# A change to a kernel

A Trainium2 kernel in raw Bass. Each change is traced through the code before it is run; then its result is given, and at the end why.

## The inputs

From the reference program:

~~~python
kernel_name = 'mk_gnn_preln_d4_gnn_r8_6fb394'
~~~

The reference program's inputs, by name, type and shape:

~~~text
x: float32 [6250, 96]
src: int32 [200000]
dst: int32 [200000]
edge_attr_32: float32 [200000, 32]
L0_gnn_W1_l: float32 [96, 96]
L0_gnn_b1: float32 [96]
L0_gnn_W1_r: float32 [96, 96]
L0_gnn_W2_l: float32 [96, 96]
L0_gnn_b2: float32 [96]
L0_gnn_W2_r: float32 [96, 96]
L1_gnn_W_self: float32 [96, 96]
L1_gnn_W_neigh: float32 [96, 96]
L1_gnn_b: float32 [96]
L2_gnn_W1_msg: float32 [96, 96]
L2_gnn_W1_edge: float32 [32, 96]
L2_gnn_W1_root: float32 [96, 96]
L2_gnn_b1: float32 [96]
L2_gnn_W2_msg: float32 [96, 96]
L2_gnn_W2_edge: float32 [32, 96]
L2_gnn_W2_root: float32 [96, 96]
L2_gnn_b2: float32 [96]
L3_gnn_W1: float32 [96, 96]
L3_gnn_b1: float32 [96]
L3_gnn_W2: float32 [96, 96]
L3_gnn_b2: float32 [96]
L3_gnn_gn1_w: float32 [96]
L3_gnn_gn1_b: float32 [96]
L3_gnn_gn1_a: float32 [96]
L3_gnn_gn2_w: float32 [96]
L3_gnn_gn2_b: float32 [96]
L3_gnn_gn2_a: float32 [96]
~~~

## The kernel

This version passes the check below. Parts that the changes do not touch are left out, as marked.

~~~python
from contextlib import ExitStack
import concourse.bass as bass
from concourse import mybir
P = 128
N, E, D, DE = 6250, 200000, 96, 32
TILES = -(-N // P)
NPAD = TILES * P
GROUP = 7
GROUPS = TILES // GROUP
HALF = 16
STEP = 2 * HALF
STEPS = -(-E // (P * STEP))
SLOTS = STEPS * STEP
TAIL = E - (P - 1) * SLOTS
MAIN, REST = 112, 15
QUAD = P // DE
BIG = 3.4028235e38
PAD_NODE = 8191
SRC_BITS = 13
WIN = 8
WINDOWS = NPAD // WIN
ROW = 32
ROWS = P * SLOTS // ROW
WIN_TILES = 3
WIN_ROWS = WIN_TILES * P // ROW
WIN_GROUP = 112
WIN_GROUPS = WINDOWS // WIN_GROUP
WIN_BLOCKS = TILES // WIN_GROUPS
QUARTER = 4
HOT_ROWS = QUARTER * WIN_TILES
CELLS = WIN * TILES
MAX_COUNT = 16.0
A_BUFS = 4
PARTS = 3
EPS = 1e-5
WEIGHTS = ["L0_gnn_W1_l", "L0_gnn_W1_r", "L0_gnn_W2_l", "L0_gnn_W2_r", "L1_gnn_W_self",
           "L1_gnn_W_neigh", "L2_gnn_W1_msg", "L2_gnn_W1_root", "L2_gnn_W2_msg",
           "L2_gnn_W2_root", "L3_gnn_W1", "L3_gnn_W2"]
BIASES = {"L0_gnn_W1_l": "L0_gnn_b1", "L0_gnn_W2_l": "L0_gnn_b2", "L1_gnn_W_self": "L1_gnn_b",
          "L2_gnn_W1_root": "L2_gnn_b1", "L2_gnn_W2_root": "L2_gnn_b2",
          "L3_gnn_W1": "L3_gnn_b1", "L3_gnn_W2": "L3_gnn_b2"}
NORMS = ["L3_gnn_gn1_w", "L3_gnn_gn1_b", "L3_gnn_gn1_a", "L3_gnn_gn2_w", "L3_gnn_gn2_b",
         "L3_gnn_gn2_a"]
STAGES = [
    ("setup",),
    ("norm",),
    ("edges", "h", "sum", "mean"),
    ("project", [("agg", "L0_gnn_W1_l"), ("h", "L0_gnn_W1_r")], "relu", "h2"),
    ("edges", "h2", "sum", "mean"),
    ("project", [("agg", "L0_gnn_W2_l"), ("h2", "L0_gnn_W2_r")], "add", "x"),
    ("norm",),
    ("edges", "h", "sum", "mean"),
    ("project", [("h", "L1_gnn_W_self"), ("agg", "L1_gnn_W_neigh")], "add", "x"),
    ("norm",),
    ("project", [("h", "L2_gnn_W1_msg")], "copy", "agg"),
    ("edges", "agg", "max", "some"),
    ("project", [("h", "L2_gnn_W1_root")], "leaky", "h2"),
    ("project", [("h2", "L2_gnn_W2_msg")], "copy", "agg"),
    ("edges", "agg", "max", "some"),
    ("project", [("h2", "L2_gnn_W2_root")], "leaky_add", "x"),
    ("norm",),
    ("edges", "h", "sum", "some"),
    ("project", [("agg", "L3_gnn_W1")], "copy", "agg2"),
    ("graphnorm", 0, "h", "h2"),
    ("edges", "h2", "sum", "some"),
    ("project", [("agg", "L3_gnn_W2")], "copy", "agg2"),
    ("graphnorm", 1, "h2", "x"),
]
def numbered():
    seen = {}
    for i, s in enumerate(STAGES):
        yield i, seen.get(s[0], 0), s
        seen[s[0]] = seen.get(s[0], 0) + 1
PASSES = [s for s in STAGES if s[0] == "edges"]
LOADS = 2 + len(WEIGHTS) + len(BIASES) + 2 * QUAD + len(NORMS)
class Chain:
    def __init__(self, engine, sem):
        self.engine, self.sem, self.n, self.reg, self.per = engine, sem, 0, None, 0
    def __call__(self, ins):
        self.n += 1
        ins.then_inc(self.sem, 1)
        self.engine.wait_ge(self.sem, self.n if self.reg is None else self.reg * self.per + self.n)
    def enter(self, reg, per, first=0):
        self.reg, self.per, self.at, self.first = reg, per, self.n, first
        self.n -= first * per
    def leave(self, trips):
        assert self.n == self.at + self.per - self.first * self.per
        self.n, self.reg = self.at + self.per * trips, None
def place(k):
    how = PASSES[k][2]
    return how, sum(s[2] == how for s in PASSES[:k])
def build(nc, a, out):
    f32, bf16, i32, f8 = mybir.dt.float32, mybir.dt.bfloat16, mybir.dt.int32, mybir.dt.float8e4
    ALU = mybir.AluOpType
    ACT = mybir.ActivationFunctionType
    AX = mybir.AxisListType
    with ExitStack() as ctx:
        def sb(name, shape, dt=f32):
            return ctx.enter_context(nc.sbuf_tensor(name, shape, dt))
        def sem(name):
            return ctx.enter_context(nc.semaphore(name))
        table = nc.dram_tensor("table", (NPAD, D), f32, kind="Internal").ap()
        running = nc.dram_tensor("running", (P * SLOTS, D), f32, kind="Internal").ap()
        keys = nc.dram_tensor("keys", (ROWS, ROW), i32, kind="Internal").ap()
        sample_rows = nc.dram_tensor("sample_rows", (P, SLOTS // ROW), f32, kind="Internal").ap()
        starts = nc.dram_tensor("starts", (NPAD + 1,), f32, kind="Internal").ap()
        adjacency = nc.dram_tensor("adjacency", (TILES, P, TILES * P // 2), bf16, kind="Internal").ap()
        edge_tail = nc.dram_tensor("edge_tail", (SLOTS, DE), f32, kind="Internal").ap()
        x = sb("x_sb", [P, TILES, D])
        h = sb("h_sb", [P, TILES, D])
        h2 = sb("h2_sb", [P, TILES, D])
        agg = sb("agg_sb", [P, TILES, D])
        tmp = sb("tmp_sb", [P, TILES, D])
        node_tile = {"x": x, "h": h, "h2": h2, "agg": agg, "agg2": tmp}
# ... lines 115 to 119 left out
        EDGE_WORDS, BLOCK_WORDS = 2 * HALF * (2 * D + DE), TILES * P // 4
# ... lines 121 to 125 left out
        parts = edge_buf[:, 0:TILES * PARTS * D // 2].bitcast(bf16).rearrange("p (t k f) -> p t k f", k=PARTS, f=D)
# ... lines 127 to 134 left out
        ident = sb("ident", [P, P])
# ... lines 136 to 188 left out
        end_i = sb("end_i", [P, TILES], i32)
        some = sb("some", [P, TILES])
        mean_scale = sb("mean_scale", [P, TILES])
        stat = sb("stat", [P, 2, TILES])
        prev_i = sb("prev_i", [P, 1], i32)
        col = sb("col", [P, 8])
        first_i = sb("first_i", [P, 1], i32)
# ... lines 196 to 198 left out
        w_all = sb("w_all", [D + 1, len(WEIGHTS), D])
        w_edge = sb("w_edge", [P, 2, QUAD, D])
        norm_p = sb("norm_p", [P, len(NORMS), D])
        node_stage = sb("node_stage", [P, 2, GROUP, D])
        nodeT = sb("nodeT", [D + 1, 2, GROUP, P])
        g_sum = sb("g_sum", [P, D])
        g_a = sb("g_a", [P, D])
        g_b = sb("g_b", [P, D])
        g_c = sb("g_c", [P, D])
        ps = ctx.enter_context(nc.psum_tensor("ps", [P, 8, 512], f32))
        ps_nodeT = [ps[0:D, 2 * i:2 * i + 2, :].rearrange("p b (t n) -> p (b t) n", n=P)[:, 0:GROUP, :]
                    for i in range(2)]
        ps_out = ps[:, 4:6, :].rearrange("p b (t n) -> p (b t) n", n=P)[:, 0:GROUP, 0:D]
        ps_outw = ps[:, 4:6, :].rearrange("p b (t n) -> p (b t) n", n=P)
        ps_eaT = [ps[:, i, :].rearrange("p (q n) -> p q n", n=P) for i in range(2)]
        ps_edge = ps[:, 2:6, 0:QUAD * D]
        ps_dec = ps[:, 0:2 * WIN_TILES, CELLS:CELLS + WIN_GROUP].rearrange("p (v k) n -> p v k n", v=2)
        ps_cells = ps[:, :, 0:CELLS].rearrange("p (b w) c -> p b w c", b=2)
        ps_bad = ps[:, 7, 0:1]
        ps_firsts = ps[:, 6, 0:P]
        ps_lastT = ps[0:D, 7, 0:P]
        ps_carry = ps[:, 7, 128:128 + D]
# ... lines 221 to 238 left out
        drained = sem("drained")
        std_in = sem("std_in")
        std_out = sem("std_out")
        sum_in = sem("sum_in")
        sum_out = sem("sum_out")
        def edge_set(name, passes):
            return dict(
                steps=sem(f"{name}_steps"),
                table_stored=sem(f"{name}_table_stored"),
                idx_ready=[sem(f"{name}_idx_ready{i}") for i in range(2)],
                gathered=[[sem(f"{name}_gathered{n}_{i}") for i in range(2)] for n in range(passes)],
                scanned=[sem(f"{name}_scanned{i}") for i in range(2)],
                stored=[sem(f"{name}_stored{i}") for i in range(2)],
                lastT_ready=sem(f"{name}_lastT_ready"),
                chain_ready=sem(f"{name}_chain_ready"),
                carry_ready=sem(f"{name}_carry_ready"),
                row_gathered=sem(f"{name}_row_gathered"),
                row_fixed=sem(f"{name}_row_fixed"),
                row_stored=sem(f"{name}_row_stored"),
                agg_gathered=sem(f"{name}_agg_gathered"))
        sets = {"sum": edge_set("sum", 5), "max": edge_set("max", 2)}
        ea_loaded = [sem(f"ea_loaded{i}") for i in range(2)]
        ea_turned = [sem(f"ea_turned{i}") for i in range(2)]
        eaT_ready = [sem(f"eaT_ready{i}") for i in range(2)]
        edge_ready = [sem(f"edge_ready{i}") for i in range(2)]
        edge_used = sem("edge_used")
        keys_made = sem("keys_made")
        keys_stored = sem("keys_stored")
        firsts_wide = sem("firsts_wide")
        firsts_turned = sem("firsts_turned")
# ... lines 269 to 284 left out
        bad_summed = sem("bad_summed")
        ok_ready = sem("ok_ready")
        dense_steps = sem("dense_steps")
        parts_ready = sem("parts_ready")
        a_loaded = [sem(f"a_loaded{i}") for i in range(A_BUFS)]
        a_used = [sem(f"a_used{i}") for i in range(A_BUFS)]
        acc_used = sem("acc_used")
        out_stored = sem("out_stored")
        marks = sem("marks")
        EDGE_PARTS = [(0, MAIN), (MAIN, P - 1), (P - 1, P)]
        def by_tile(v):
            return v.rearrange("(t p) f -> p t f", p=P)
# ... lines 297 to 300 left out
        LAST = TILES - 1
        LAST_N = N - LAST * P
# ... lines 303 to 305 left out
            def load_edges(to, v, done):
                for p0, p1 in EDGE_PARTS:
                    part = v[p0 * SLOTS:min(p1 * SLOTS, E)]
                    w = part.shape[0] // (p1 - p0)
                    sp.dma_start(to[p0:p1, 0:w], part.rearrange("(p s) -> p s", s=w)).then_inc(done, 16)
            def store_running(r, hf, q, n):
                sp.wait_ge(q["scanned"][hf], r + STEPS * n + 2)
                sp.dma_start(running_rows[:, bass.ds(r * (STEP * D) + hf * HALF * D, HALF * D)],
                             run[:, hf, :, :].rearrange("p s f -> p (s f)")).then_inc(q["stored"][hf], 16)
            def load_attributes(r, hf):
                at = bass.ds(r * (STEP * DE) + hf * HALF * DE, HALF * DE)
                for p0, p1 in EDGE_PARTS:
                    v = a["edge_attr_32"][p0 * SLOTS:p1 * SLOTS, :] if p1 < P else edge_tail
                    sp.dma_start(ea[p0:p1, hf, :, :].rearrange("p s f -> p (s f)"),
                                 v.rearrange("(p s) f -> p (s f)", s=SLOTS)[:, at]).then_inc(ea_loaded[hf], 16)
# ... lines 321 to 347 left out
            def store_blocks(first, end):
                with sp.Fori(first, end) as g:
                    for i in range(WIN_BLOCKS):
                        sp.wait_ge(cells_copied, g * (4 * WIN_BLOCKS) + 4 * i + 4 + 2)
                        sp.sem_inc(marks, 1)
                        sp.dma_start(adjacency[bass.ds(g * WIN_BLOCKS + i, 1), :, :].rearrange("a p n -> (a p) n"),
                                     block_stage[:, i, :, :].rearrange("p t n -> p (t n)").bitcast(bf16)
                                     ).then_inc(block_stored, 16)
                        sp.wait_ge(block_stored, g * (16 * WIN_BLOCKS) + 16 * i + 16)
                        sp.sem_inc(stage_free, 1)
# ... lines 358 to 405 left out
        def _(pool):
# ... lines 407 to 415 left out
            def gather(to, frm, idx, done):
                pool.indirect_dma_start(to, None, frm, bass.IndirectOffsetOnAxis(ap=idx, axis=0)
                                        ).then_inc(done, 16)
# ... lines 419 to 437 left out
            def edge_pass(q, n):
                with pool.Fori(0, STEPS) as r:
                    for hf in range(2):
                        pool.wait_ge(q["table_stored"], 16 * (n + 1))
                        pool.wait_ge(q["idx_ready"][hf], r + (STEPS + 1) * n + 1)
                        pool.wait_ge(q["scanned"][hf], r + STEPS * n + 1)
                        pool.sem_inc(marks, 1)
                        for s in range(HALF):
                            gather(msg[:, hf, s, :], table, idx_stage[:, hf, s:s + 1], q["gathered"][n][hf])
                for hf in range(2):
                    pool.wait_ge(q["stored"][hf], 16 * STEPS * (n + 1) + 16)
                gather(fix_row[:, :], running, first_i[:, :], q["row_gathered"])
                pool.wait_ge(q["row_fixed"], n + 1)
                pool.indirect_dma_start(running, bass.IndirectOffsetOnAxis(ap=first_i[:, :], axis=0),
                                        fixed[:, :], None).then_inc(q["row_stored"], 16)
                pool.wait_ge(q["row_stored"], 16 * (n + 1))
                for t in range(TILES):
                    gather(agg[:, t, :], running, end_i[:, t:t + 1], q["agg_gathered"])
            pool.wait_ge(ok_ready, 1)
            dense = pool.value_load(ok_i[0:1, 0:1], min_val=0, max_val=1)
            for i, k, stage in numbered():
# ... lines 459 to 467 left out
        def _(act):
            for s in (lhs_ready, *eaT_ready):
                act.sem_inc(s, 1)
            act.sem_inc(cells_copied, 2)
            def copy_keys(g):
                act.wait_ge(dec_turned, g + 1)
                for v in range(2):
                    at = bass.ds(g * (WIN_GROUP // QUARTER), WIN_GROUP // QUARTER)
                    act.copy(colsT[:, v, at, :, :].rearrange("p q j w -> p j q w"),
                             ps_dec[:, v, :, :].rearrange("p j (q w) -> p j q w", w=QUARTER)
                             ).then_inc(colsT_ready, 1)
            def copy_blocks(g):
                for i in range(WIN_BLOCKS):
                    act.wait_ge(stage_free, g * WIN_BLOCKS + i + 1)
                    for c in range(4):
                        cells = ps_cells[:, c % 2, :, :]
                        act.wait_ge(cells_ready, g * (4 * WIN_BLOCKS) + 4 * i + c + 3)
                        act.activation(junk[:, c % 2, :].rearrange("p (w c) -> p w c", c=CELLS), cells, ACT.Relu,
                                       bias=neg_max[:, :],
                                       accum_out=over[:, bass.ds(g * (4 * WIN_BLOCKS) + 4 * i + c, 1)])
                        act.copy(block_stage[:, i, :, c * 32:(c + 1) * 32].rearrange("p t (w d) -> p w d t", d=WIN),
                                 cells.rearrange("p w (d t) -> p w d t", t=TILES), saturate=False
                                 ).then_inc(cells_copied, 1)
            copy_keys(0)
            with act.Fori(0, WIN_GROUPS - 1) as g:
                copy_keys(g + 1)
                copy_blocks(g)
            copy_blocks(WIN_GROUPS - 1)
            roots = 0
            for i, k, stage in numbered():
                act.wait_ge(stage_done, i)
                if stage[0] in ("norm", "graphnorm"):
                    roots += 1
                    v = stat[:, 1, :] if stage[0] == "norm" else g_b[:, :]
                    act.wait_ge(std_in, roots)
                    act.activation(v, v, ACT.Sqrt).then_inc(std_out, 1)
                elif stage[0] == "project":
                    n = len(stage[1])
                    with act.Fori(0, GROUPS) as r:
                        act.wait_ge(transposed, r + GROUPS * k + 1)
                        for j, (name, _) in enumerate(stage[1]):
                            last = act.copy(node_stage[:, j, :, :],
                                            node_tile[name][:, bass.ds(r * GROUP, GROUP), :])
                        last.then_inc(staged, 1)
                        act.wait_ge(transposed, r + GROUPS * k + 2)
                        act.wait_ge(projected, r + GROUPS * k + 1)
                        for j in range(n):
                            last = act.copy(nodeT[0:D, j, :, :], ps_nodeT[j])
                        last.then_inc(lhs_ready, 1)
                elif stage[0] == "edges" and stage[2] == "max":
                    m = place(k)[1]
                    with act.Fori(0, STEPS) as r:
                        for hf in range(2):
                            act.wait_ge(ea_turned[hf], r + STEPS * m + 1)
                            act.wait_ge(edge_ready[hf], r + STEPS * m + 1)
                            act.copy(eaT[:, hf, :, :], ps_eaT[hf]).then_inc(eaT_ready[hf], 1)
        @block.tensor
        def _(pe):
            for s in (transposed, projected, *edge_ready, *a_used):
                pe.sem_inc(s, 1)
# ... lines 528 to 530 left out
            pe.wait_ge(firsts_wide, 1)
            pe.transpose(ps_firsts, firsts[:, :], ident[:, :]).then_inc(firsts_turned, 1)
            pe.wait_ge(wide_ready, 1)
            pe.transpose(ps_lastT, wide[:, :], ident[:, :]).then_inc(wideT_ready, 1)
# ... lines 535 to 562 left out
            pe.wait_ge(bad_ready, 1)
            pe.matmul(ps_bad, ones[:, :], bad[:, 0:1], start=True, stop=True).then_inc(bad_summed, 1)
            pe.wait_ge(ok_ready, 1)
            dense = pe.value_load(ok_i[0:1, 0:1], min_val=0, max_val=1)
            def dense_pass(n):
                pe.wait_ge(parts_ready, n + 1)
                with pe.Fori(0, GROUPS) as r:
                    for b in range(GROUP):
                        buf = b % A_BUFS
                        uses = len(range(buf, GROUP, A_BUFS))
                        pe.wait_ge(a_loaded[buf], r * (16 * uses) + 16 * (uses * GROUPS * n + b // A_BUFS + 1))
                        pe.wait_ge(acc_used, r * GROUP + TILES * n + b + 1)
                        pe.sem_inc(marks, 1)
                        for t in range(TILES):
                            last = pe.matmul(ps[:, b, 0:PARTS * D], a_buf[:, buf, t, :],
                                             parts[:, t, :, :].rearrange("p k f -> p (k f)"),
                                             start=(t == 0), stop=(t == TILES - 1))
                        last.then_inc(a_used[buf], 1)
            def mend(q, n):
                pe.wait_ge(q["scanned"][1], STEPS * (n + 1) + 1)
                pe.transpose(ps_lastT, run[:, 1, HALF - 1, :], ident[:, :]).then_inc(q["lastT_ready"], 1)
                pe.wait_ge(q["chain_ready"], n + 1)
                pe.transpose(ps_carry, chainT[:, 0:P], ident[0:D, 0:D]).then_inc(q["carry_ready"], 1)
            sums = 0
            for i, k, stage in numbered():
# ... lines 588 to 609 left out
                elif stage[0] == "edges":
# ... lines 611 to 616 left out
                    else:
                        with pe.Fori(0, STEPS) as r:
                            for hf in range(2):
# ... lines 620 to 625 left out
                                last.then_inc(ea_turned[hf], 1)
                                pe.wait_ge(eaT_ready[hf], r + STEPS * m + 2)
                                pe.wait_ge(edge_used, r * 2 + 2 * STEPS * m + hf + 1)
                                for g in range(HALF // QUAD):
                                    last = pe.matmul(ps_edge[:, g, :], eaT[:, hf, g, :],
                                                     w_edge[:, m, :, :].rearrange("p q f -> p (q f)"),
                                                     start=True, stop=True)
                                last.then_inc(edge_ready[hf], 1)
                        mend(sets[how], m)
        @block.vector
        def _(dve):
            chain = Chain(dve, dve_done)
# ... lines 638 to 642 left out
            dve.sem_inc(build_hot, 1)
            def end_stage(ins, i):
                ins.then_inc(stage_done, 1)
                dve.wait_ge(stage_done, i + 1)
            def over_tiles(v):
                return v.unsqueeze(1).to_broadcast([P, TILES, D])
            def over_features(v):
                return v.unsqueeze(2).to_broadcast([P, TILES, D])
            for v, value in ((src, 0), (dst_i, PAD_NODE), (prev_i, -1), (ones, 1.0),
                             (w_edge, 0.0), (w_all[D:D + 1, :, :], 0.0), (nodeT[D:D + 1, :, :, :], 1.0),
                             (chainT[:, 0:1], 0.0), (edge_buf, 0.0), (bad, 0.0), (neg_max, -MAX_COUNT), (keep[:, 0:1], 0.0)):
# ... lines 654 to 664 left out
            def below(near, table_row, v, rows):
                shape = [near.shape[0], near.shape[1], near.shape[2]]
                chain(dve.tensor_tensor(near, table_row, v.unsqueeze(2).to_broadcast(shape), ALU.is_lt))
                chain(dve.tensor_reduce(rows, near, AX.X, ALU.add))
            def find_partition(v, near, find):
                n, g = v.shape[0], v.shape[1]
                below(near, firsts[0:n, :].unsqueeze(1).to_broadcast([n, g, P]), v, find[0][:, :])
                chain(dve.tensor_scalar(find[0][:, :], find[0][:, :], -1.0, 0.0, ALU.add, ALU.max))
            def find_row(v, rows, find, idx):
                below(rows, rows, v, find[1][:, :])
                chain(dve.tensor_scalar(find[1][:, :], find[1][:, :], -1.0, 0.0, ALU.add, ALU.max))
                chain(dve.scalar_tensor_tensor(out=find[0][:, :], in0=find[0][:, :], scalar=float(SLOTS // ROW),
                                               in1=find[1][:, :], op0=ALU.mult, op1=ALU.add))
                dve.tensor_copy(idx[:, :], find[0][:, :]).then_inc(find_ready, 1)
            def count_below(v, rows_i, near, find):
                chain(dve.tensor_scalar(rows_i, rows_i, SRC_BITS, None, ALU.logical_shift_right))
                below(near, rows_i, v, find[1][:, :])
# ... lines 682 to 733 left out
            def one_hot(to, v, c):
                n = to.shape[2]
                shape = [P, HOT_ROWS, n // 2, 2]
                return dve.tensor_tensor(
                    to.rearrange("p m (n t) -> p m n t", t=2),
                    iota_c[:, 0:n].rearrange("p (n t) -> p n t", t=2).unsqueeze(1).to_broadcast(shape),
                    cols[:, v, c * HOT_ROWS:(c + 1) * HOT_ROWS, :].unsqueeze(2).to_broadcast(shape), ALU.is_equal)
# ... lines 741 to 781 left out
            chain(dve.tensor_reduce(bad[:, 1:2], over[:, :], AX.X, ALU.max))
            dve.tensor_tensor(bad[:, 0:1], bad[:, 0:1], bad[:, 1:2], ALU.max).then_inc(bad_ready, 1)
            dve.wait_ge(bad_summed, 1)
            dve.tensor_scalar(ok_i[:, :], ps_bad, 0.0, None, ALU.is_equal).then_inc(ok_ready, 1)
            dve.wait_ge(ok_ready, 1)
            dense = dve.value_load(ok_i[0:1, 0:1], min_val=0, max_val=1)
            end_stage(dve.tensor_copy(col[:, 7:8], col[:, 7:8]), 0)
            masks = [keep[:, :], crossT[:, :], join]
            def dense_pass(n, source, scale):
                step = dense_chain
                step(dve.tensor_copy(parts[:, :, 0, :], source[:, :, :]))
                step(dve.tensor_tensor(tmp[:, :, :], source[:, :, :], parts[:, :, 0, :], ALU.subtract))
                step(dve.tensor_copy(parts[:, :, 1, :], tmp[:, :, :]))
                dve.tensor_tensor(parts[:, :, 2, :], tmp[:, :, :], parts[:, :, 1, :], ALU.subtract
                                  ).then_inc(parts_ready, 1)
                with dve.Fori(0, GROUPS) as r:
                    step.enter(r, GROUP)
                    for b in range(GROUP):
                        buf = b % A_BUFS
                        uses = len(range(buf, GROUP, A_BUFS))
                        dve.wait_ge(a_used[buf], r * uses + uses * GROUPS * n + b // A_BUFS + 2)
                        dve.wait_ge(acc_used, r * GROUP + TILES * n + b + GROUP)
                        step(dve.tensor_reduce(part_sum[:, b % 2, :],
                                               ps[:, b, 0:PARTS * D].rearrange("p (k f) -> p f k", k=PARTS),
                                               AX.X, ALU.add))
                        dve.tensor_scalar(agg[:, bass.ds(r * GROUP + b, 1), :].rearrange("p t f -> p (t f)"),
                                          part_sum[:, b % 2, :], scale[:, bass.ds(r * GROUP + b, 1)], None, ALU.mult
                                          ).then_inc(acc_used, 1)
                    step.leave(GROUPS)
                dve.wait_ge(acc_used, TILES * (n + 1) + GROUP)
            def edge_pass(how, n, scale):
                q, step = sets[how], gather_chain[how]
                op0, op1 = (ALU.mult, ALU.add) if how == "sum" else (ALU.min, ALU.max)
                step(dve.memset(run[:, 1, HALF - 1, :], 0.0))
                for hf in range(2):
                    dve.tensor_copy(idx_stage[:, hf, :], src[:, hf * HALF:(hf + 1) * HALF]
                                    ).then_inc(q["idx_ready"][hf], 1)
                with dve.Fori(0, STEPS) as r:
                    step.enter(r, 2 * HALF)
                    for hf in range(2):
                        step(dve.tensor_copy(keep_stage[:, hf, :], keep[:, bass.ds(r * STEP + hf * HALF, HALF)]))
                        dve.wait_ge(q["gathered"][n][hf], r * (16 * HALF) + 16 * HALF)
                        dve.tensor_copy(idx_stage[:, hf, :], src[:, bass.ds(r * STEP + STEP + hf * HALF, HALF)]
                                        ).then_inc(q["idx_ready"][hf], 1)
                        if how == "max":
                            dve.wait_ge(edge_ready[hf], r + STEPS * n + 2)
                            v = msg[:, hf, :, :].rearrange("p (g q) f -> p g (q f)", q=QUAD)
                            dve.tensor_tensor(v, v, ps_edge, ALU.add).then_inc(edge_used, 1)
                            dve.wait_ge(edge_used, r * 2 + 2 * STEPS * n + hf + 2)
                        dve.wait_ge(q["stored"][hf], r * 16 + 16 * STEPS * n + 16)
                        prev = run[:, 1 - hf, HALF - 1, :]
                        for s in range(HALF):
                            last = dve.scalar_tensor_tensor(
                                out=run[:, hf, s, :], in0=prev, scalar=keep_stage[:, hf, s:s + 1],
                                in1=msg[:, hf, s, :], op0=op0, op1=op1)
                            prev = run[:, hf, s, :]
                            if s < HALF - 1:
                                step(last)
                        last.then_inc(q["scanned"][hf], 1)
                        dve.wait_ge(q["scanned"][hf], r + STEPS * n + 2)
                    step.leave(STEPS)
                dve.wait_ge(q["lastT_ready"], n + 1)
                dve.tensor_tensor_scan(chainT[:, 1:P + 1], crossT[:, :], ps_lastT, 0.0, op0, op1
                                       ).then_inc(q["chain_ready"], 1)
                dve.wait_ge(q["carry_ready"], n + 1)
                dve.wait_ge(q["row_gathered"], 16 * (n + 1))
                dve.scalar_tensor_tensor(out=fixed[:, :], in0=ps_carry, scalar=join, in1=fix_row[:, :],
                                         op0=op0, op1=op1).then_inc(q["row_fixed"], 1)
                dve.wait_ge(q["agg_gathered"], 16 * TILES * (n + 1))
                step(dve.tensor_tensor(agg[:, :, :], agg[:, :, :], over_features(scale[:, :]), ALU.mult))
            roots = sums = groups = 0
            for i, k, stage in numbered():
                if stage[0] == "norm":
                    roots += 1
                    m, v = stat[:, 0, :], stat[:, 1, :]
                    chain(dve.tensor_reduce(m, x[:, :, :], AX.X, ALU.add))
                    chain(dve.tensor_scalar(m, m, -1.0 / D, None, ALU.mult))
                    chain(dve.tensor_tensor(tmp[:, :, :], x[:, :, :], over_features(m), ALU.add))
                    chain(dve.tensor_tensor(h[:, :, :], tmp[:, :, :], tmp[:, :, :], ALU.mult))
                    chain(dve.tensor_reduce(v, h[:, :, :], AX.X, ALU.add))
                    dve.tensor_scalar(v, v, 1.0 / D, EPS, ALU.mult, ALU.add).then_inc(std_in, 1)
                    dve.wait_ge(std_out, roots)
                    chain(dve.reciprocal(v, v))
                    chain(dve.tensor_tensor(h[:, :, :], tmp[:, :, :], over_features(v), ALU.mult))
                    end_stage(dve.tensor_scalar(h[:, :, :], h[:, :, :], 0.0, None, ALU.max), i)
                elif stage[0] == "project":
                    _, _, how, to = stage
                    to = node_tile[to]
                    steps = {"relu": 0, "add": 0, "copy": 0, "leaky": 1, "leaky_add": 2}[how]
                    with dve.Fori(0, GROUPS) as r:
                        chain.enter(r, steps)
                        at = (slice(None), bass.ds(r * GROUP, GROUP), slice(None))
                        dve.wait_ge(projected, r + GROUPS * k + 2)
                        if how == "relu":
                            last = dve.tensor_scalar(to[at], ps_out, 0.0, None, ALU.max)
                        elif how == "add":
                            last = dve.tensor_tensor(to[at], to[at], ps_out, ALU.add)
                        elif how == "copy":
                            last = dve.tensor_copy(to[at], ps_out)
                        else:
                            chain(dve.tensor_tensor(tmp[at], agg[at], ps_out, ALU.add))
                            c = h2 if how == "leaky" else tmp
                            last = dve.scalar_tensor_tensor(out=c[at], in0=tmp[at], scalar=0.01, in1=tmp[at],
                                                            op0=ALU.mult, op1=ALU.max)
                            if how == "leaky_add":
                                chain(last)
                                last = dve.tensor_tensor(x[at], x[at], tmp[at], ALU.add)
                        last.then_inc(drained, 1)
                        chain.leave(GROUPS)
                    dve.wait_ge(drained, GROUPS * (k + 1) + 1)
                    end_stage(dve.tensor_copy(col[:, 7:8], col[:, 7:8]), i)
                elif stage[0] == "graphnorm":
                    _, which, identity, to = stage
                    w, b, scale = (norm_p[:, 3 * which + j, :] for j in range(3))
                    def mask_pads():
                        chain(dve.tensor_scalar(tmp[:, LAST, :], tmp[:, LAST, :], valid, None, ALU.mult))
                    def sum_nodes(v):
                        dve.tensor_reduce(g_sum[:, :], v[:, :, :].rearrange("p t f -> p f t"), AX.X,
                                          ALU.add).then_inc(sum_in, 1)
# ... lines 901 to 922 left out
                    if to == "x":
                        chain(last)
                        last = dve.tensor_tensor(x[:, :, :], x[:, :, :], h2[:, :, :], ALU.add)
                    end_stage(last, i)
                elif stage[0] == "edges":
                    how, n = place(k)
                    scale = {"mean": mean_scale, "some": some}[stage[3]]
                    if how == "sum":
                        with dve.If(dense):
                            dense_pass(n, node_tile[stage[1]], scale)
                        with dve.Else():
                            edge_pass(how, n, scale)
                    else:
# ... lines 936 to 944 left out
_INS = ["x", "src", "dst", "edge_attr_32", "L2_gnn_W1_edge", "L2_gnn_W2_edge"] + WEIGHTS + list(BIASES.values()) + NORMS
def kernel(**inputs):
# ... lines 947 to 951 left out
    for name in _INS:
        v = np.ascontiguousarray(inputs[name])
        arrays[f"in_{name}"] = v
        aps[name] = nc.dram_tensor(f"in_{name}", v.shape, mybir.dt.from_np(v.dtype), kind="ExternalInput").ap()
    out = nc.dram_tensor("out", (N, D), mybir.dt.float32, kind="ExternalOutput").ap()
# ... lines 957 to 960 left out
~~~

## The check

Each version is built for the chip and then run in the instruction-level simulator with its race detector on. The run must end, and the outputs must be finite and agree with the reference within bounds. A version can fail by a data race, a semaphore race, a deadlock, NaN or inf, wrong values, a read of memory that it has not written, or a refusal by the build. The simulator fills memory that was never written with NaN and refuses most reads of bytes that still belong to an earlier tile. The race detector takes semaphore waits and drains, with what follows from them, as order. Queue order serves between TensorE's matmuls and transposes, except in the row-tile case below; on another engine it does not order a compute instruction's write after an earlier compute instruction's read, whatever the distance. It also counts as data races, when nothing orders them, two engines on one PSUM bank and 32-partition quadrant, reads included; two matmuls from different row tiles of one tiling mode into one bank and quadrant; and two Pool instructions in which different Q7 cores both read or both write the same 16 partitions, the cores being counted from each operand's start partition. A wait on an engine's compute instruction covers its earlier compute instructions. Most reads of SBUF or PSUM bytes last written under another tensor's name are refused, padding included.

## Change 1, to the kernel above

~~~diff
--- before.py
+++ after.py
@@ -43,27 +43,23 @@
          "L3_gnn_gn2_a"]
 STAGES = [
     ("setup",),
-    ("norm",),
-    ("edges", "h", "sum", "mean"),
-    ("project", [("agg", "L0_gnn_W1_l"), ("h", "L0_gnn_W1_r")], "relu", "h2"),
-    ("edges", "h2", "sum", "mean"),
-    ("project", [("agg", "L0_gnn_W2_l"), ("h2", "L0_gnn_W2_r")], "add", "x"),
-    ("norm",),
-    ("edges", "h", "sum", "mean"),
-    ("project", [("h", "L1_gnn_W_self"), ("agg", "L1_gnn_W_neigh")], "add", "x"),
-    ("norm",),
-    ("project", [("h", "L2_gnn_W1_msg")], "copy", "agg"),
-    ("edges", "agg", "max", "some"),
-    ("project", [("h", "L2_gnn_W1_root")], "leaky", "h2"),
-    ("project", [("h2", "L2_gnn_W2_msg")], "copy", "agg"),
-    ("edges", "agg", "max", "some"),
-    ("project", [("h2", "L2_gnn_W2_root")], "leaky_add", "x"),
-    ("norm",),
-    ("edges", "h", "sum", "some"),
-    ("project", [("agg", "L3_gnn_W1")], "copy", "agg2"),
+    ("norm", "norm parts"),
+    ("edges", "h", "sum", "mean", None),
+    ("project", [("agg", "L0_gnn_W1_l"), ("h", "L0_gnn_W1_r")], "relu", "h2", "parts", None),
+    ("edges", "h2", "sum", "mean", None),
+    ("project", [("agg", "L0_gnn_W2_l"), ("h2", "L0_gnn_W2_r")], "add", "x", "norm parts", None),
+    ("edges", "h", "sum", "mean", None),
+    ("project", [("h", "L1_gnn_W_self"), ("agg", "L1_gnn_W_neigh")], "add", "x", "norm", None),
+    ("project", [("h", "L2_gnn_W1_msg")], "copy", "agg", "", None),
+    ("edges", "agg", "max", "some", ("h", "L2_gnn_W1_root", "h2")),
+    ("project", [("h2", "L2_gnn_W2_msg")], "copy", "agg", "", (0, "h2", "leaky")),
+    ("edges", "agg", "max", "some", ("h2", "L2_gnn_W2_root", "h")),
+    ("combine", (1, "h", "leaky_add"), "norm parts"),
+    ("edges", "h", "sum", "some", None),
+    ("project", [("agg", "L3_gnn_W1")], "copy", "agg2", "", None),
     ("graphnorm", 0, "h", "h2"),
-    ("edges", "h2", "sum", "some"),
-    ("project", [("agg", "L3_gnn_W2")], "copy", "agg2"),
+    ("edges", "h2", "sum", "some", None),
+    ("project", [("agg", "L3_gnn_W2")], "copy", "agg2", "", None),
     ("graphnorm", 1, "h2", "x"),
 ]
 def numbered():
@@ -189,7 +185,8 @@
         end_i = sb("end_i", [P, TILES], i32)
         some = sb("some", [P, TILES])
         mean_scale = sb("mean_scale", [P, TILES])
-        stat = sb("stat", [P, 2, TILES])
+        group_mean = sb("group_mean", [P, GROUP])
+        group_var = sb("group_var", [P, GROUP])
         prev_i = sb("prev_i", [P, 1], i32)
         col = sb("col", [P, 8])
         first_i = sb("first_i", [P, 1], i32)
@@ -214,6 +211,8 @@
         ps_edge = ps[:, 2:6, 0:QUAD * D]
         ps_dec = ps[:, 0:2 * WIN_TILES, CELLS:CELLS + WIN_GROUP].rearrange("p (v k) n -> p v k n", v=2)
         ps_cells = ps[:, :, 0:CELLS].rearrange("p (b w) c -> p b w c", b=2)
+        ps_rootT = ps[0:D, 6, 0:P]
+        ps_root = ps[:, 7, 384:384 + D]
         ps_bad = ps[:, 7, 0:1]
         ps_firsts = ps[:, 6, 0:P]
         ps_lastT = ps[0:D, 7, 0:P]
@@ -255,13 +254,19 @@
                 row_gathered=sem(f"{name}_row_gathered"),
                 row_fixed=sem(f"{name}_row_fixed"),
                 row_stored=sem(f"{name}_row_stored"),
-                agg_gathered=sem(f"{name}_agg_gathered"))
+                agg_gathered=[sem(f"{name}_agg_gathered{g}") for g in range(GROUPS)])
         sets = {"sum": edge_set("sum", 5), "max": edge_set("max", 2)}
         ea_loaded = [sem(f"ea_loaded{i}") for i in range(2)]
         ea_turned = [sem(f"ea_turned{i}") for i in range(2)]
         eaT_ready = [sem(f"eaT_ready{i}") for i in range(2)]
         edge_ready = [sem(f"edge_ready{i}") for i in range(2)]
         edge_used = sem("edge_used")
+        root_staged = sem("root_staged")
+        root_turned = sem("root_turned")
+        root_lhs_ready = sem("root_lhs_ready")
+        root_projected = sem("root_projected")
+        root_copied = sem("root_copied")
+        combined = sem("combined")
         keys_made = sem("keys_made")
         keys_stored = sem("keys_stored")
         firsts_wide = sem("firsts_wide")
@@ -285,7 +290,6 @@
         bad_summed = sem("bad_summed")
         ok_ready = sem("ok_ready")
         dense_steps = sem("dense_steps")
-        parts_ready = sem("parts_ready")
         a_loaded = [sem(f"a_loaded{i}") for i in range(A_BUFS)]
         a_used = [sem(f"a_used{i}") for i in range(A_BUFS)]
         acc_used = sem("acc_used")
@@ -452,7 +456,7 @@
                                         fixed[:, :], None).then_inc(q["row_stored"], 16)
                 pool.wait_ge(q["row_stored"], 16 * (n + 1))
                 for t in range(TILES):
-                    gather(agg[:, t, :], running, end_i[:, t:t + 1], q["agg_gathered"])
+                    gather(agg[:, t, :], running, end_i[:, t:t + 1], q["agg_gathered"][t // GROUP])
             pool.wait_ge(ok_ready, 1)
             dense = pool.value_load(ok_i[0:1, 0:1], min_val=0, max_val=1)
             for i, k, stage in numbered():
@@ -493,34 +497,63 @@
                 copy_keys(g + 1)
                 copy_blocks(g)
             copy_blocks(WIN_GROUPS - 1)
+            def group_root(r, before):
+                act.wait_ge(std_in, r + before + 1)
+                act.activation(group_var[:, :], group_var[:, :], ACT.Sqrt).then_inc(std_out, 1)
             roots = 0
             for i, k, stage in numbered():
                 act.wait_ge(stage_done, i)
-                if stage[0] in ("norm", "graphnorm"):
+                if stage[0] == "graphnorm":
+                    act.wait_ge(std_in, roots + 1)
+                    act.activation(g_b[:, :], g_b[:, :], ACT.Sqrt).then_inc(std_out, 1)
                     roots += 1
-                    v = stat[:, 1, :] if stage[0] == "norm" else g_b[:, :]
-                    act.wait_ge(std_in, roots)
-                    act.activation(v, v, ACT.Sqrt).then_inc(std_out, 1)
+                elif stage[0] in ("norm", "combine"):
+                    for r in range(GROUPS):
+                        group_root(r, roots)
+                    roots += GROUPS
                 elif stage[0] == "project":
-                    n = len(stage[1])
-                    with act.Fori(0, GROUPS) as r:
+                    n, norm, waits = len(stage[1]), "norm" in stage[4], stage[5] is not None
+                    def stage_group(r):
                         act.wait_ge(transposed, r + GROUPS * k + 1)
+                        if waits:
+                            act.wait_ge(combined, r + 1)
                         for j, (name, _) in enumerate(stage[1]):
                             last = act.copy(node_stage[:, j, :, :],
                                             node_tile[name][:, bass.ds(r * GROUP, GROUP), :])
                         last.then_inc(staged, 1)
+                    def copy_turned(r):
                         act.wait_ge(transposed, r + GROUPS * k + 2)
                         act.wait_ge(projected, r + GROUPS * k + 1)
                         for j in range(n):
                             last = act.copy(nodeT[0:D, j, :, :], ps_nodeT[j])
                         last.then_inc(lhs_ready, 1)
+                    stage_group(0)
+                    with act.Fori(0, GROUPS - 1) as r:
+                        copy_turned(r)
+                        stage_group(r + 1)
+                        if norm:
+                            group_root(r, roots)
+                    copy_turned(GROUPS - 1)
+                    if norm:
+                        group_root(GROUPS - 1, roots)
+                        roots += GROUPS
                 elif stage[0] == "edges" and stage[2] == "max":
                     m = place(k)[1]
+                    source, _, to = stage[4]
                     with act.Fori(0, STEPS) as r:
+                        act.copy(node_stage[:, 0, 0, :], node_tile[source][:, bass.ds(r, 1), :]
+                                 .rearrange("p t f -> p (t f)")).then_inc(root_staged, 1)
                         for hf in range(2):
                             act.wait_ge(ea_turned[hf], r + STEPS * m + 1)
                             act.wait_ge(edge_ready[hf], r + STEPS * m + 1)
                             act.copy(eaT[:, hf, :, :], ps_eaT[hf]).then_inc(eaT_ready[hf], 1)
+                            if hf == 0:
+                                act.wait_ge(root_turned, r + STEPS * m + 1)
+                                act.copy(nodeT[0:D, 0, 0, :], ps_rootT).then_inc(root_lhs_ready, 1)
+                            else:
+                                act.wait_ge(root_projected, r + STEPS * m + 1)
+                                act.copy(node_tile[to][:, bass.ds(r, 1), :].rearrange("p t f -> p (t f)"),
+                                         ps_root).then_inc(root_copied, 1)
         @block.tensor
         def _(pe):
             for s in (transposed, projected, *edge_ready, *a_used):
@@ -565,7 +598,6 @@
             pe.wait_ge(ok_ready, 1)
             dense = pe.value_load(ok_i[0:1, 0:1], min_val=0, max_val=1)
             def dense_pass(n):
-                pe.wait_ge(parts_ready, n + 1)
                 with pe.Fori(0, GROUPS) as r:
                     for b in range(GROUP):
                         buf = b % A_BUFS
@@ -631,6 +663,14 @@
                                                      w_edge[:, m, :, :].rearrange("p q f -> p (q f)"),
                                                      start=True, stop=True)
                                 last.then_inc(edge_ready[hf], 1)
+                                if hf == 0:
+                                    pe.wait_ge(root_staged, r + STEPS * m + 1)
+                                    pe.transpose(ps_rootT, node_stage[:, 0, 0, :], ident[:, :]
+                                                 ).then_inc(root_turned, 1)
+                                else:
+                                    pe.wait_ge(root_lhs_ready, r + STEPS * m + 1)
+                                    pe.matmul(ps_root, nodeT[:, 0, 0, :], w_all[:, WEIGHTS.index(stage[4][1]), :],
+                                              start=True, stop=True).then_inc(root_projected, 1)
                         mend(sets[how], m)
         @block.vector
         def _(dve):
@@ -787,13 +827,8 @@
             dense = dve.value_load(ok_i[0:1, 0:1], min_val=0, max_val=1)
             end_stage(dve.tensor_copy(col[:, 7:8], col[:, 7:8]), 0)
             masks = [keep[:, :], crossT[:, :], join]
-            def dense_pass(n, source, scale):
+            def dense_pass(n, scale):
                 step = dense_chain
-                step(dve.tensor_copy(parts[:, :, 0, :], source[:, :, :]))
-                step(dve.tensor_tensor(tmp[:, :, :], source[:, :, :], parts[:, :, 0, :], ALU.subtract))
-                step(dve.tensor_copy(parts[:, :, 1, :], tmp[:, :, :]))
-                dve.tensor_tensor(parts[:, :, 2, :], tmp[:, :, :], parts[:, :, 1, :], ALU.subtract
-                                  ).then_inc(parts_ready, 1)
                 with dve.Fori(0, GROUPS) as r:
                     step.enter(r, GROUP)
                     for b in range(GROUP):
@@ -809,6 +844,11 @@
                                           ).then_inc(acc_used, 1)
                     step.leave(GROUPS)
                 dve.wait_ge(acc_used, TILES * (n + 1) + GROUP)
+            def take_group(q, n, g, scale, step):
+                dve.wait_ge(q["agg_gathered"][g], 16 * GROUP * (n + 1))
+                at = (slice(None), slice(g * GROUP, (g + 1) * GROUP), slice(None))
+                step(dve.tensor_tensor(agg[at], agg[at], scale[:, at[1]].unsqueeze(2).to_broadcast([P, GROUP, D]),
+                                       ALU.mult))
             def edge_pass(how, n, scale):
                 q, step = sets[how], gather_chain[how]
                 op0, op1 = (ALU.mult, ALU.add) if how == "sum" else (ALU.min, ALU.max)
@@ -847,47 +887,94 @@
                 dve.wait_ge(q["row_gathered"], 16 * (n + 1))
                 dve.scalar_tensor_tensor(out=fixed[:, :], in0=ps_carry, scalar=join, in1=fix_row[:, :],
                                          op0=op0, op1=op1).then_inc(q["row_fixed"], 1)
-                dve.wait_ge(q["agg_gathered"], 16 * TILES * (n + 1))
-                step(dve.tensor_tensor(agg[:, :, :], agg[:, :, :], over_features(scale[:, :]), ALU.mult))
-            roots = sums = groups = 0
+                if how == "sum":
+                    for g in range(GROUPS):
+                        take_group(q, n, g, scale, step)
+            def split(v, w, at):
+                chain(dve.tensor_copy(parts[:, at[1], 0, :], v[at]))
+                chain(dve.tensor_tensor(w[at], v[at], parts[:, at[1], 0, :], ALU.subtract))
+                chain(dve.tensor_copy(parts[:, at[1], 1, :], w[at]))
+                chain(dve.tensor_tensor(parts[:, at[1], 2, :], w[at], parts[:, at[1], 1, :], ALU.subtract))
+            STEPS_OF = {"": 0, "norm": 7, "parts": 4, "norm parts": 11}
+            def go_on(then, to, r, before):
+                at = (slice(None), bass.ds(r * GROUP, GROUP), slice(None))
+                shape = [P, GROUP, D]
+                if "norm" in then:
+                    m, v = group_mean[:, :], group_var[:, :]
+                    chain(dve.tensor_reduce(m, x[at], AX.X, ALU.add))
+                    chain(dve.tensor_scalar(m, m, -1.0 / D, None, ALU.mult))
+                    chain(dve.tensor_tensor(tmp[at], x[at], m.unsqueeze(2).to_broadcast(shape), ALU.add))
+                    chain(dve.tensor_tensor(h[at], tmp[at], tmp[at], ALU.mult))
+                    chain(dve.tensor_reduce(v, h[at], AX.X, ALU.add))
+                    dve.tensor_scalar(v, v, 1.0 / D, EPS, ALU.mult, ALU.add).then_inc(std_in, 1)
+                    dve.wait_ge(std_out, r + before + 1)
+                    chain(dve.reciprocal(v, v))
+                    chain(dve.scalar_tensor_tensor(out=h[at], in0=tmp[at], scalar=0.0,
+                                                   in1=v.unsqueeze(2).to_broadcast(shape),
+                                                   op0=ALU.max, op1=ALU.mult))
+                    to = h
+                if "parts" in then:
+                    split(to, tmp, at)
+            def combine(what, g):
+                n, base, how = what
+                at = (slice(None), slice(g * GROUP, (g + 1) * GROUP), slice(None))
+                base = node_tile[base]
+                take_group(sets["max"], n, g, some, chain)
+                chain(dve.tensor_tensor(tmp[at], agg[at], base[at], ALU.add))
+                c = base if how == "leaky" else tmp
+                last = dve.scalar_tensor_tensor(out=c[at], in0=tmp[at], scalar=0.01, in1=tmp[at],
+                                                op0=ALU.mult, op1=ALU.max)
+                if how == "leaky":
+                    last.then_inc(combined, 1)
+                else:
+                    chain(last)
+                    chain(dve.tensor_tensor(x[at], x[at], tmp[at], ALU.add))
+            roots = sums = 0
             for i, k, stage in numbered():
                 if stage[0] == "norm":
-                    roots += 1
-                    m, v = stat[:, 0, :], stat[:, 1, :]
-                    chain(dve.tensor_reduce(m, x[:, :, :], AX.X, ALU.add))
-                    chain(dve.tensor_scalar(m, m, -1.0 / D, None, ALU.mult))
-                    chain(dve.tensor_tensor(tmp[:, :, :], x[:, :, :], over_features(m), ALU.add))
-                    chain(dve.tensor_tensor(h[:, :, :], tmp[:, :, :], tmp[:, :, :], ALU.mult))
-                    chain(dve.tensor_reduce(v, h[:, :, :], AX.X, ALU.add))
-                    dve.tensor_scalar(v, v, 1.0 / D, EPS, ALU.mult, ALU.add).then_inc(std_in, 1)
-                    dve.wait_ge(std_out, roots)
-                    chain(dve.reciprocal(v, v))
-                    chain(dve.tensor_tensor(h[:, :, :], tmp[:, :, :], over_features(v), ALU.mult))
-                    end_stage(dve.tensor_scalar(h[:, :, :], h[:, :, :], 0.0, None, ALU.max), i)
+                    with dve.Fori(0, GROUPS) as r:
+                        chain.enter(r, STEPS_OF[stage[1]])
+                        go_on(stage[1], h, r, roots)
+                        chain.leave(GROUPS)
+                    roots += GROUPS
+                    end_stage(dve.tensor_copy(col[:, 7:8], col[:, 7:8]), i)
+                elif stage[0] == "combine":
+                    dve.wait_ge(root_copied, STEPS * (stage[1][0] + 1))
+                    for g in range(GROUPS):
+                        combine(stage[1], g)
+                        go_on(stage[2], h, g, roots)
+                    roots += GROUPS
+                    end_stage(dve.tensor_copy(col[:, 7:8], col[:, 7:8]), i)
                 elif stage[0] == "project":
-                    _, _, how, to = stage
+                    _, _, how, to, then, what = stage
                     to = node_tile[to]
-                    steps = {"relu": 0, "add": 0, "copy": 0, "leaky": 1, "leaky_add": 2}[how]
-                    with dve.Fori(0, GROUPS) as r:
-                        chain.enter(r, steps)
+                    def take_product(r):
                         at = (slice(None), bass.ds(r * GROUP, GROUP), slice(None))
                         dve.wait_ge(projected, r + GROUPS * k + 2)
                         if how == "relu":
                             last = dve.tensor_scalar(to[at], ps_out, 0.0, None, ALU.max)
                         elif how == "add":
                             last = dve.tensor_tensor(to[at], to[at], ps_out, ALU.add)
-                        elif how == "copy":
+                        else:
                             last = dve.tensor_copy(to[at], ps_out)
-                        else:
-                            chain(dve.tensor_tensor(tmp[at], agg[at], ps_out, ALU.add))
-                            c = h2 if how == "leaky" else tmp
-                            last = dve.scalar_tensor_tensor(out=c[at], in0=tmp[at], scalar=0.01, in1=tmp[at],
-                                                            op0=ALU.mult, op1=ALU.max)
-                            if how == "leaky_add":
-                                chain(last)
-                                last = dve.tensor_tensor(x[at], x[at], tmp[at], ALU.add)
                         last.then_inc(drained, 1)
-                        chain.leave(GROUPS)
+                        if then:
+                            dve.wait_ge(drained, r + GROUPS * k + 2)
+                            go_on(then, to, r, roots)
+                    if what:
+                        dve.wait_ge(root_copied, STEPS * (what[0] + 1))
+                        combine(what, 0)
+                        for g in range(GROUPS):
+                            if g + 1 < GROUPS:
+                                combine(what, g + 1)
+                            take_product(g)
+                    else:
+                        with dve.Fori(0, GROUPS) as r:
+                            chain.enter(r, STEPS_OF[then])
+                            take_product(r)
+                            chain.leave(GROUPS)
+                    if "norm" in then:
+                        roots += GROUPS
                     dve.wait_ge(drained, GROUPS * (k + 1) + 1)
                     end_stage(dve.tensor_copy(col[:, 7:8], col[:, 7:8]), i)
                 elif stage[0] == "graphnorm":
@@ -923,13 +1010,17 @@
                     if to == "x":
                         chain(last)
                         last = dve.tensor_tensor(x[:, :, :], x[:, :, :], h2[:, :, :], ALU.add)
+                    else:
+                        chain(last)
+                        split(h2, tmp, (slice(None),) * 3)
+                        last = dve.tensor_copy(col[:, 7:8], col[:, 7:8])
                     end_stage(last, i)
                 elif stage[0] == "edges":
                     how, n = place(k)
                     scale = {"mean": mean_scale, "some": some}[stage[3]]
                     if how == "sum":
                         with dve.If(dense):
-                            dense_pass(n, node_tile[stage[1]], scale)
+                            dense_pass(n, scale)
                         with dve.Else():
                             edge_pass(how, n, scale)
                     else:
~~~

### Trace

1. Hunks in order.
- STAGES: norms fold into projects and a `combine` stage; root projections move into the max edge passes; `parts` is split in the producing stage.
- `stat` [P,2,49] becomes `group_mean`/`group_var` [P,7].
- New PSUM views: `ps_rootT` (bank 6, partitions 0-95, columns 0-127) and `ps_root` (bank 7, 128 partitions, columns 384-479).
- `agg_gathered` becomes 7 semaphores; `root_*` and `combined` are new; `parts_ready` goes.
- Pool: gathers count on `agg_gathered[t // GROUP]`.
- ScalarE: `group_root`, pipelined project staging, root copies in the max pass.
- TensorE: no `parts_ready` wait; a root transpose and a root matmul per max step.
- VectorE: `take_group`, `split`, `go_on`, `combine`; a shorter max `edge_pass`; graphnorm 0 ends in `split`.

2. Space and constants. TILES = 49, GROUPS = 7, STEPS = ceil(200000/4096) = 49. So one root tile per max step covers all 49 tiles. `stat` took 392 bytes per partition and the two new tensors take 56, so SBUF shrinks. Six extra semaphores per set (12), six new names and one removed give 17 more. The full count cannot be formed here.

3. Is the chain count right in `go_on`? Norm: reduce, scale, subtract, square, reduce, reciprocal, scalar_tensor_tensor = 7 chained; the variance affine goes to `std_in`. `split` chains 4. `STEPS_OF` has 7, 4 and 11, which match the assertion in `leave`. The fused `max` then `mult` equals relu of the product because the reciprocal deviation is positive.

4. Does the square root pair up? First norm: VectorE sends `std_in` 1..7 and waits `std_out` at r+1; ScalarE waits r+0+1 and answers. Next norm is in the project with `roots` = 7: both sides wait from 8. Both add GROUPS once per stage. `group_var` is rewritten only after the chained reciprocal and product are finished. Closed by `dve.wait_ge(std_out, r + before + 1)`.

5. Can pipelined project staging hang? ScalarE does `stage_group(0)`, then for r=0 `copy_turned(0)`, `stage_group(1)`, `group_root(0)`. VectorE's norm for group 0 needs `projected` 7k+2 (generally r+7k+2), which needs only `copy_turned(0)`. `stage_group(1)` needs `transposed` 7k+2, already reached at `copy_turned(0)`. At r=5 it stages group 6, then `copy_turned(6)` and `group_root(6)` follow. No cycle in the printed waits.

6. Does writing `h` in the project that reads `h` (L1) spoil an unread group? VectorE writes `h` group r after `projected` r, which follows `staged` for r. Group r+1 is separate bytes. Ordered.

7. The `what` project: combine(0), then combine(1), product 0, and so on. ScalarE waits `combined` r+1 before reading `h2`; only the leaky combine increments it, 7 times. Product g overwrites `agg` group g after combine(g), whose read of `agg` is chained. Each `agg_gathered[g]` receives 7*16 = 112 per pass, and the wait is 112*(n+1). Pass 1 cannot begin before all seven groups have been taken. That holds.

8. Removal of `parts_ready`: which wait now orders TensorE's reads of `parts` after `split`? In `dense_pass` only `a_loaded` and `acc_used` remain. The head of TensorE's stage loop is left out, so a `stage_done` wait there cannot be decided.

9. Root work within the max loop. TensorE trip r, hf 0: waits `root_staged`, transposes into bank 6, increments `root_turned`. ScalarE copies bank 6 to `nodeT` and increments `root_lhs_ready`. Hf 1: TensorE matmul into bank 7, `root_projected`; ScalarE copies bank 7 to `node_tile[to]`. Next trip: can TensorE write `ps_root` while ScalarE still reads it? At r=1 TensorE waits `root_lhs_ready` at 2 (m=0), incremented by a ScalarE instruction after the r=0 root copy, and such a wait covers the earlier ones. The transpose into bank 6 at r=1 waits `root_staged` 2, issued after the r=0 copy of `ps_rootT`. Middle trips are ordered.

10. The last trip, r=48, m=0. TensorE: edge matmuls increment `edge_ready[1]`, then `pe.matmul(ps_root, ...)` increments `root_projected` to 49. ScalarE: `act.wait_ge(root_projected, 49)`, then `act.copy(..., ps_root).then_inc(root_copied, 1)`, a read of bank 7 on all four quadrants. No next trip follows. TensorE goes to `mend`: `pe.wait_ge(q["scanned"][1], STEPS * (n + 1) + 1)`, i.e. 50, then `pe.transpose(ps_lastT, ...)`, where `ps_lastT = ps[0:D, 7, 0:P]` is bank 7, partitions 0-95.
Does `scanned[1]` = 50 carry ScalarE's root copy? VectorE's last scan waits `gathered`, `edge_ready[1]` at 50, `edge_used` and `stored`. `edge_ready[1]` is incremented before the root matmul is even issued. The latest ScalarE work behind it is `eaT_ready[1]`, which precedes the root copy on ScalarE's queue. `gathered` comes from Pool, whose printed waits are table, index and `scanned`; `stored` comes from SP, waiting on `scanned`. None reaches the last root copy.

11. Is there another wait on `root_copied`? The printed ones are VectorE's, at the head of the later project and combine stages: `dve.wait_ge(root_copied, STEPS * (what[0] + 1))`. They come after `mend`. VectorE also reads `ps_lastT` in `tensor_tensor_scan` and `ps_carry` (bank 7) in the fix-up, both behind TensorE, the second also behind Pool's `row_gathered`, and none of these waits reaches the last root copy, so these too are unordered with ScalarE's read.

12. Do disjoint columns (0-127 against 384-479) save it? The Trainium skill's PSUM page states that two engines conflict per bank and 32-partition quadrant, not per address, reads included. Quadrants 0-2 are shared. In time, 16 scans separate the two, but the detector goes by waits. The max pass is always taken, whatever `dense` holds, so this is met in any run.

13. Other new accesses: `nodeT` row D keeps its ones from setup; `h2` and `h` as root targets are not the sources of their own passes (h to h2, h2 to h). Operands are legal: ScalarE reads PSUM, fp32 throughout. No build refusal or wrong value appears.

14. Weighing. The bank 7 conflict between ScalarE's last `ps_root` copy and `mend` has no closing wait on any printed line, and it is certain under an order-based detector. The `parts` ordering is undecided, and would be the same kind of fault. The forecast is a data race on PSUM bank 7 at the end of the first max pass.

Verdict before the run: it fails with a data race (chance of passing: 8 in 100).

### Result

The version failed with a data race.

~~~text
PsumBankConflict: PSUM bank conflict (core 0): PE WRITE(ps) and the earlier Activation READ(ps) both use PSUM bank 7, partitions 0-31, and nothing orders them: the earlier instruction is Activation instruction #770 and engine PE is only synchronized with Activation instructions through #769.
Prior Instruction I-4041 : ACT TensorCopy out=[dt.float32@h2_sb_set:R[Activation_tmp_4042][[4704, 128], [1, 96]]] in=[dt.float32@ps_set+3968:[[4096, 128], [1, 96]]]  update:S[root_copied]++1
Current Instruction I-6253 :  PE Matmult wait:S[max_scanned1]>=50 out=[dt.float32@ps_set+3584:[[4096, 96], [1, 128]]] in=[dt.float32@ident_set:[[128, 128], [1, 128]], dt.float32@edge_and_blocks_set+6048:[[13440, 128], [1, 96]]] start_tensor_calc=True stop_tensor_calc=True is_transpose=True tile_size=(128, 128) tile_position=(0, 0)  update:S[max_lastT_ready]++1
~~~

## Trying a fix

Step 10 found this fault: Activation #770 is its root copy from bank 7, incrementing `root_copied`, while PE's `ps_lastT` transpose waits only for `max_scanned1` at 50, which reaches #769. A wait on `root_copied` before `mend` also covers the `ps_rootT` reads and VectorE's later bank 7 reads.

~~~diff
--- before.py
+++ after.py
@@ -672,4 +672,5 @@
                                     pe.matmul(ps_root, nodeT[:, 0, 0, :], w_all[:, WEIGHTS.index(stage[4][1]), :],
                                               start=True, stop=True).then_inc(root_projected, 1)
+                        pe.wait_ge(root_copied, STEPS * (m + 1))
                         mend(sets[how], m)
         @block.vector
~~~

ScalarE increments `root_copied` once per trip, so the new wait takes 49 in the first max pass and 98 in the second. The last root matmul is issued before the wait, so no cycle forms. VectorE reads bank 7 only behind `lastT_ready` or `carry_ready` and inherits the order. The remaining risk is a hidden second fault: `parts` without `parts_ready`, attribute or adjacency prefetches in left-out lines, and the regrouped gathers. A pass is more likely than not. Chance of passing: 80 in 100.

The patched version passed the check.

The run confirms that `pe.wait_ge(root_copied, STEPS * (m + 1))` cures the fault; the patched version was not run on a chip. The wait sits after the loop, so it gives up only a possible overlap of the last root copy with `mend`. The forecast's "VectorE reads bank 7 only behind `lastT_ready` or `carry_ready`" holds for the max pass: setup reads `ps_bad` behind `bad_summed`. Its prefetch risk guessed at left-out lines.

## Why change 1 failed

The check and the Trainium skill's PSUM page give the deciding rule: two engines on one bank and 32-partition quadrant conflict even at different columns, reads included. Before the change, ScalarE did not touch bank 7 in a max pass, so `mend` needed no order against it. The hazard is real on a chip if the accesses overlap. Sixteen VectorE scans normally lie between them, so actual harm is unclear.

The trace in hindsight. The forecast was right. Step 10 decided it by taking the last trip by hand, and step 12 supplied the bank and quadrant rule; both hold. Step 8 left open what orders the `parts` reads, resting on left-out lines. The patched version has no `parts_ready` wait either and was not flagged, so an unprinted wait, likely on `stage_done`, orders them wherever the dense branch ran. The unordered VectorE reads of step 11 are gone in the patched version, because they follow `mend`'s transposes, which now come after the wait for `root_copied`.

To carry over. When work in a PSUM bank is added to a loop, trace the final trip: the cross-engine wait that the next trip supplied is missing there. Check what the code after the loop does to the same bank and quadrants, whatever the columns.
